# A change to a kernel

A Trainium2 kernel in raw Bass. Each change is traced through the code before it is run; then its result is given, and at the end why.

## The inputs

The reference program's inputs, by name, type and shape:

~~~text
L0_attn_u: float32 [4, 1024, 256]
L0_attn_in_w: float32 [256, 768]
L0_attn_in_b: float32 [768]
L0_attn_short_w: float32 [768, 3]
L0_attn_short_b: float32 [768]
L0_attn_mlp_w1: float32 [3, 64]
L0_attn_mlp_b1: float32 [64]
L0_attn_mlp_w2: float32 [64, 64]
L0_attn_mlp_b2: float32 [64]
L0_attn_mlp_w3: float32 [64, 64]
L0_attn_mlp_b3: float32 [64]
L0_attn_mlp_wo: float32 [64, 256]
L0_attn_freq: float32 [1, 64]
L0_attn_filt_bias: float32 [256]
L0_attn_out_w: float32 [256, 256]
L0_attn_out_b: float32 [256]
L0_ffn_w1: float32 [1024, 256]
L0_ffn_b1: float32 [1024]
L0_ffn_w2: float32 [256, 1024]
L0_ffn_b2: float32 [256]
L0_c: float32 [4, 256]
L0_wmod: float32 [256, 1536]
L1_attn_Wq: float32 [256, 1024]
L1_attn_Wk: float32 [256, 256]
L1_attn_Wv: float32 [256, 256]
L1_attn_Wo: float32 [1024, 256]
L1_ffn_Wr: float32 [256, 8]
L1_ffn_br: float32 [8]
L1_ffn_W1: float32 [8, 256, 256]
L1_ffn_b1: float32 [8, 256]
L1_ffn_W2: float32 [8, 256, 256]
L1_ffn_b2: float32 [8, 256]
L1_c: float32 [4, 256]
L1_wmod: float32 [256, 1536]
~~~

## The kernel

This version passes the check below. Parts that the changes do not touch are left out, as marked.

~~~python
from contextlib import ExitStack
import numpy as np
import concourse.bass as bass
from concourse import mybir
F32 = mybir.dt.float32
F32R = mybir.dt.float32r
U32 = mybir.dt.uint32
ALU = mybir.AluOpType
ACT = mybir.ActivationFunctionType
AX = mybir.AxisListType.X
P = 128
B, L, D = 4, 1024, 256
NT = L // P
ND = D // P
HALF = 512
NHALF = L // HALF
EPS = 1e-5
S = 256
NB = L // S
ST = S // P
# ... lines 21 to 38 left out
BLOCKS = tuple((0, j) for j in range(4)) + tuple((1, j) for j in range(8))
# ... lines 40 to 56 left out
        rows = [(u + 2, n - 8)] if n >= 8 else []
    return [(w, i) for w, i in rows if w < HEADS]
EXPERTS, TOPK = 8, 2
# ... lines 60 to 73 stand in the diff
        "q_loaded0": 160, "sum_loaded": 256, "inverse_stored": 256, "inverse_loaded": 256, "rope_stored1": 48,
        "k_loaded0": 48, "w1_loaded0": 16, "w1_loaded1": 16, "expert_loaded0": 48, "expert_loaded1": 48,
        "x_next_loaded": 16, "l0_loaded": 112}
SETUP = -1
MADE = {"mod_picked": 1, "var_done": 2, "rstd_done": 2, "hrow_done": 8, "hT_done": 4, "h_lo_done": 4}
# ... lines 79 to 82 left out
def shape_constants():
# ... lines 84 to 86 left out
    fwd = np.concatenate([np.cos(ang), np.sin(ang)], axis=1)
    fwd = fwd.reshape(2, ST, P, 2 * S).transpose(2, 0, 1, 3)
    inv = np.concatenate([np.sin(ang[S:]), -np.cos(ang[S:]), np.cos(ang[S:]) + np.sin(ang[S:])], axis=1).T / S
    inv = inv.reshape(3 * ST, P, S).transpose(1, 0, 2)
# ... lines 91 to 96 left out
    decay = np.exp(-t * np.abs(deltas)).reshape(NT, P, D).transpose(1, 0, 2)
# ... lines 98 to 103 left out
    return {"fwd": c(fwd), "inv": c(inv), "zT": c(z.T), "decay": c(decay), "rope": c(rope)}
def adaln_hyena_binffn_gqa_moe(nc, d, out, gate_scratch, kf_scratch, q_scratch, k_scratch, inverse_scratch, scratch):
    es = ExitStack()
    with es:
        def sb(name, shape, dt=F32, stack=es):
            return stack.enter_context(nc.sbuf_tensor(name, shape, dt))
# ... lines 110 to 117 left out
        mrow = sb("mrow", [P, L])
        wr = sb("wr", [P, 2, ND, EXPERTS], F32R)
        br = sb("br", [1, EXPERTS])
# ... lines 121 to 127 stand in the diff
        alpha1 = sb("alpha1", [P, NH1])
        rows = sb("rows", [P, 2, D])
        alpha2 = sb("alpha2", [P, D])
# ... lines 131 to 134 left out
        terms, gates, escale = mix[:, 0:3, :], mix[:, 4:8, :], mix[:, 3:9:5, :]
# ... lines 136 to 147 left out
        work = sb("work", [P, 4, HALF])
# ... lines 149 to 152 left out
        with ExitStack() as a:
# ... lines 154 to 156 left out
            out_w = sb("out_w", [P, ND, D], F32, a)
            fwd = sb("fwd", [P, ST, 2 * S], F32, a)
            with ExitStack() as ak:
                inv = sb("inv", [P, 3 * ST, S], F32, ak)
                Kf = sb("Kf", [P, NB, 3, ST * D], F32, ak)
                with ExitStack() as a0:
                    fwd_old = sb("fwd_old", [P, ST, 2 * S], F32, a0)
                    kern = sb("kern", [P, NT, D], F32, a0)
                    decay = sb("decay", [P, NT, D], F32, a0)
                    w2T = sb("w2T", [P, NH1, D], F32, a0)
# ... lines 167 to 172 stand in the diff
                    wr_raw = sb("wr_raw", [P, ND, EXPERTS], F32, a0)
                    cT = sb("cT", [P, 2, ND, B], F32, a0)
                    grow = sb("grow", [B, 2, 2 * D], F32, a0)
                    ones = sb("ones", [P, P], F32, a0)
                with ExitStack() as a1:
                    x1 = sb("x1", [P, L], F32, a1)
                    x0 = sb("x0", [P, ND, L], F32, a1)
                    vx = sb("vx", [P, ND, L], F32, a1)
                    vrow = sb("vrow", [P, NT, D], F32, a1)
                    Ya = sb("Ya", [P, NB - 1, 3, ST * D], F32, a1)
# ... lines 183 to 187 left out
                       rope[:, :, :].rearrange("p c n -> p (c n)")[:, 0:QKV]]
            three = lambda flat: flat[:, 0:3 * ST * D].rearrange("p (k n) -> p k n", k=3)
# ... lines 190 to 195 stand in the diff
        with ExitStack() as a:
            with ExitStack() as a3:
# ... lines 198 to 254 left out
        def load_next(dma, h):
            cols = slice(h * HALF, (h + 1) * HALF)
            one = flat_split(2 * h + 1)[32:HD]
            for half in (0, HD):
                dma(qhh[half:half + HD, 1, cols].bitcast(F32), one[:, 0:2])\
                    .then_inc(q_loaded(1)[0] if h else s["next_loaded"], 16)
            dma(q2[0:HD, 1, cols].bitcast(F32), one[:, 2:4])\
                .then_inc(q2_loaded(1)[0] if h else s["next_loaded"], 16)
        ps = es.enter_context(nc.psum_tensor("ps", [P, 8, HALF], F32))
        weights_stored = sem("weights_stored")
        stored = sem("stored")
# ... lines 266 to 272 stand in the diff
                 "q_loaded0",
                 "q_loaded1", "q_loaded2", "q2_loaded0", "q2_loaded1", "k_loaded0", "k_loaded1", "v_done", "nm_done", "nmr_done", "m_loaded0",
# ... lines 275 to 277 left out
                 "expert_loaded0", "expert_loaded1", "egelu_done", "x_done"]
# ... lines 279 to 282 left out
        freed = [sem(f"freed{i}") for i in range(8)]
        now = {"batch": SETUP}
        def at(name, n):
            if now["batch"] == SETUP:
                return s[name], n
            return s[name], n + MADE.get(name, 0) + now["batch"] * EACH.get(name, 0)
# ... lines 289 to 299 left out
                return at("low_pool", len(POOL_LOW) * u + POOL_LOW.index((c, j)) + 1)
            return at("low_dve", len(DVE_LOW) * u + DVE_LOW.index((c, j)) + 1)
# ... lines 302 to 308 stand in the diff
            if j == 1:
                return at("prod_done", 1)
            return at("re_read", 1)
# ... lines 312 to 315 left out
        class Banks:
# ... lines 317 to 321 left out
            def take(self, pe, key, n=1, until=None, at=None, counted=True):
                if at is None:
                    while self.at % n:
                        self.at += 1
                    b = self.low + self.at % (8 - self.low)
                    self.at += n
                else:
                    b = at
                for q in range(b, b + n):
                    if self.owner[q] is not None:
                        pe.wait_ge(*self.owner[q])
                self.uses[b] += counted
                if until is None:
                    self.frees[b] += 1
                    until = (freed[b], self.frees[b])
                for q in range(b, b + n):
                    self.owner[q] = until
                self.chunk[self.batch, key] = (b, self.uses[b])
                return b
# ... lines 341 to 346 left out
        bk = Banks()
# ... lines 348 to 356 left out
        def _(pe):
# ... lines 358 to 384 left out
            def gate(layer):
# ... lines 386 to 391 left out
            def filtered(layer):
# ... lines 393 to 397 left out
                for h in range(NHALF):
                    b = bk.take(pe, ("filter", layer, h), at=h)
                    w = fw1[:, :] if layer == 0 else fw23[:, layer - 1, :]
                    src = zT if layer == 0 else sine
# ... lines 402 to 420 left out
            gate(0)
# ... lines 422 to 424 left out
            b = bk.take(pe, ("alpha2",), at=GATE_BANK[1])
# ... lines 426 to 430 left out
            for t in range(0, NT, 2):
                b = bk.take(pe, ("kern", t), until=at("kern_done", t // 2 + 1), at=(6, 7, 0, 1)[t // 2])
                for u in range(2):
                    i = mm(ps[:, b, u * D:(u + 1) * D], sine[:, (t + u) * P:(t + u + 1) * P], fwo[:, :],
# ... lines 435 to 441 stand in the diff
                for dt in range(ND):
                    b = bk.take(pe, ("ln", k, h, dt), until=at("hT_done", (k * NHALF + h) * ND + dt + 1),
                                at=(2, 3, 5, 4)[2 * h + dt] if now["batch"] == SETUP else None)
                    for u in range(4):
                        t = 4 * h + u
                        if dt == 0:
                            pe.wait_ge(*at("hrow_done", k * NT + t + 1))
# ... lines 449 to 452 left out
            for m in range(1, NB):
# ... lines 454 to 535 left out
            def slot(u, n):
                cols = BLOCKS[n] + columns(u, *BLOCKS[n])
# ... lines 538 to 564 left out
            def gated_rows(dt):
                pe.wait_ge(*at("vx_done", dt + 1))
# ... lines 567 to 572 left out
            def up_rows(n, e):
                for h in range(NHALF):
                    b = bk.take(pe, ("up", n, h), until=at("conv_done", n + 1), at=(2 * n + 4 * (n // 4)) % 8 + h)
                    split_mm(ps[:, b, :], lambda a, q: in_w[:, a, q, e * P:(e + 1) * P],
                             lambda a, q: hT[:, a, q, h * HALF:(h + 1) * HALF], ND).then_inc(ready[b], 1)
            def spectra(j):
                pe.wait_ge(*at("vrow_done", NHALF * (ND - 1) + j // 2 + 1))
                b = bk.take(pe, ("vf", j), 3, at=VBANK[j],
                            until=spectrum_read(j))
                for c in range(2):
                    for f in range(ST):
                        for q in range(ST):
                            i = mm(ps[:, b + c, f * D:(f + 1) * D], fwd[:, q, (ST * c + f) * P:(ST * c + f + 1) * P],
                                   vrow[:, ST * j + q, :], start=q == 0, stop=q == ST - 1)
                    if c == 0:
                        i.then_inc(s["re_done"], 1)
# ... lines 589 to 601 stand in the diff
                        i = mm(ps[:, b, u * S:(u + 1) * S], Yf[blk][:, q // ST, cols], inv[:, q, :],
                               start=q == 0, stop=q == 3 * ST - 1)
                    if u:
# ... lines 605 to 610 stand in the diff
                        for q in range(ND):
                            i = mm(ps[:, b, u * D:(u + 1) * D], x0[:, q, (t + u) * P:(t + u + 1) * P], out_w[:, q, :],
                                   start=q == 0, stop=q == ND - 1)
                    i.then_inc(ready[b], 1)
            def turn_first():
                b = bk.take(pe, ("first",), until=at("first_hi", 1))
                pe.wait_ge(*at("hrow_done", LN_MOE * NT + 1))
# ... lines 618 to 620 left out
            def route():
                pe.wait_ge(*at("first_lo", 1))
                b = bk.take(pe, ("router",))
                split_mm(ps[0:1, b, 0:EXPERTS], lambda a, q: first[:, a, q:q + 1], lambda a, q: wr[:, a, q, :], ND)\
                    .then_inc(ready[b], 1)
            def first_layer(k, h):
                pe.wait_ge(*at("w1_split", k + 1))
# ... lines 628 to 631 left out
            def second_layer(t):
                b = bk.take(pe, ("moe2", t))
# ... lines 634 to 639 left out
            for bi in range(B):
                begin(bi)
                pe.wait_ge(*at("h_lo_done", 0))
                if bi:
                    pe.wait_ge(*at("l0_loaded", 0))
# ... lines 645 to 647 left out
                    up_rows(n, e)
                gated_rows(1)
# ... lines 650 to 657 stand in the diff
                inverse(3)
                normed(LN_FFN, 0)
                long_out(1)
                for h in range(NHALF):
                    h_ready(LN_FFN, h)
                    for n in range(NH1):
                        if (h, n) == (0, FFN_TURN):
                            normed(LN_FFN, 1)
                        b = bk.take(pe, ("ffn1", h, n), until=at("gelu_done", h * NH1 + n + 1))
# ... lines 667 to 669 left out
                for t in range(0, NT, 2):
                    b = bk.take(pe, ("ffn2", t))
# ... lines 672 to 745 left out
        def _(act):
# ... lines 747 to 749 left out
            for dst, src in ((fw1[:, :], d["L0_attn_mlp_w1"]), (fb[:, 3:4], d["L0_attn_freq"])):
                load(dst, src, allow_slow_non_contiguous=True).then_inc(s["loaded_first"], 16)
# ... lines 752 to 772 left out
            A(alpha2[:, :], ps[:, b, 0:D], ACT.Copy, scale=1.0 / HID).then_inc(freed[b], 1)
# ... lines 774 to 776 left out
            def normed(k, h, mod):
                for dt in range(ND):
# ... lines 779 to 784 left out
                    A(hT[:, 0, dt, h * HALF:(h + 1) * HALF], ps[:, b, :], ACT.Identity, **args)\
                        .then_inc(s["hT_done"], 1)
            copy_spectrum(0)
            act.wait_ge(*at("mod_picked", 1))
# ... lines 789 to 808 left out
            def exps(u, c, j):
                n = NBLK * u + 4 * c + j
                lo, hi = max(c * HALF, j * P), (c + 1) * HALF
                b = bk.wait(act, ("cols", u, c, j))
# ... lines 813 to 840 left out
            for bi in range(B):
                begin(bi)
                act.wait_ge(*at("tap_made", 1))
                for n, e in enumerate(E_ORDER):
                    if n == 5:
                        gated_rows(0)
                    dst = tapped(e)
                    for h in range(NHALF):
                        b = bk.wait(act, ("up", n, h))
                        A(dst[:, h * HALF:(h + 1) * HALF], ps[:, b, :], ACT.Identity, scale=short_w[:, e, 2:3],
                          bias=tap_b[:, e:e + 1]).then_inc(s["tap_done"], 1)
# ... lines 852 to 857 left out
                act.wait_ge(*at("mod_picked", 1))
# ... lines 859 to 904 left out
                for h in range(NHALF):
                    normed(LN_MOE, h, modb[:, 1, 2:4])
                    for k in range(TOPK):
                        if h == 0:
                            act.wait_ge(*at(f"expert_loaded{k}", 16 * 3))
                        for n in range(ND):
                            b = bk.wait(act, ("moe1", k, h, n))
                            A(geT[:, k * ND + n, h * HALF:(h + 1) * HALF], ps[:, b, :], ACT.Gelu,
                              bias=b1e[:, k, n:n + 1]).then_inc(s["egelu_done"], 1)
# ... lines 914 to 917 left out
        def _(dve):
            begin(SETUP)
            V = nc.vector
            def modulation(layer):
                b = bk.wait(dve, ("modT", layer))
                V.tensor_copy(modT[:, layer, :, :, :].rearrange("p k t b -> p (k t b)"), ps[:, b, 0:4 * ND * B])\
                    .then_inc(freed[b], 1)
# ... lines 925 to 927 left out
            def copy_gate(layer):
                b = bk.wait(dve, ("gate", layer))
                V.tensor_copy(grow[:, layer, :], ps[0:B, b, :]).then_inc(freed[b], 1)
            def bound_gate(layer):
# ... lines 932 to 939 left out
                V.tensor_tensor(grow[:, layer, :], gabs, gsgn, ALU.mult).then_inc(s["gate_rows"], 1)
                dve.drain()
            def angles(layer):
# ... lines 943 to 947 left out
                for h in range(NHALF):
                    b = bk.wait(dve, ("filter", layer, h))
                    V.tensor_scalar(ang[:, h * HALF:(h + 1) * HALF], ps[0:FILT, b, :], fb[:, layer:layer + 1],
                                    fb[:, 3:4], ALU.add, ALU.mult).then_inc(freed[b], 1)
# ... lines 952 to 959 left out
                V.scalar_tensor_tensor(out=ang[:, :], in0=turn[:, :], scalar=-TWO_PI_LO, in1=ang[:, :],
                                       op0=ALU.mult, op1=ALU.add)
# ... lines 962 to 964 left out
            def mix_spectrum(m):
# ... lines 966 to 968 left out
                V.tensor_tensor(Kf[:, m, 1, :], ps[:, b, :], Kf[:, m, 2, :], ALU.add).then_inc(s["kf_mixed"], 1)
# ... lines 970 to 973 left out
            copy_gate(0)
            dve.wait_ge(*at("loaded_rows", 16))
# ... lines 976 to 984 stand in the diff
                    dve.wait_ge(*at("x_loaded", 16))
                for q in (t, t + 1):
                    V.bn_stats(stat[:, q, :], x[:, q, :])
            def stats(src, tiles):
                for t in tiles:
                    V.bn_stats(stat[:, t, :], src[:, t, :])
            def normed(k, h, src):
# ... lines 992 to 996 left out
                V.tensor_scalar(var[:, four], mv[:, four, 1], EPS, None, ALU.add).then_inc(s["var_done"], 1)
                dve.wait_ge(*at("rstd_done", k * NHALF + h + 1))
                for t in range(4 * h, 4 * h + 4):
                    V.tensor_scalar(hrow[:, t, :], src[:, t, :], mv[:, t, 0:1], rstd[:, t:t + 1],
                                    ALU.subtract, ALU.mult).then_inc(s["hrow_done"], 1)
            def h_low(k, h):
                for dt in range(ND):
                    n = (k * NHALF + h) * ND + dt
                    cols = slice(h * HALF, (h + 1) * HALF)
                    dve.wait_ge(*at("hT_done", n + 1))
# ... lines 1007 to 1014 left out
            def pick_first(bi):
                V.tensor_copy(modn[:, :, :].rearrange("p k t -> p (k t)"),
                              modT[:, 0, 0:2, :, :].rearrange("p k t b -> p (k t) b")[:, :, bi:bi + 1]
                              .rearrange("p n b -> p (n b)")).then_inc(s["mod_picked"], 1)
# ... lines 1019 to 1022 left out
            for h in range(NHALF):
                four = slice(4 * h, 4 * h + 4)
                V.tensor_scalar(var[:, four], mv[:, four, 1], EPS, None, ALU.add).then_inc(s["var_done"], 1)
            pick_first(0)
            for h in range(NHALF):
                dve.wait_ge(*at("rstd_done", h + 1))
                for t in range(4 * h, 4 * h + 4):
                    V.tensor_scalar(hrow[:, t, :], x[:, t, :], mv[:, t, 0:1], rstd[:, t:t + 1],
                                    ALU.subtract, ALU.mult).then_inc(s["hrow_done"], 1)
# ... lines 1032 to 1044 left out
            dve.wait_ge(*at("loaded", 16 * NLOADED))
            split([wr[:, a, :, :] for a in range(2)], wr_raw[:, :, :])
            mix_spectrum(3)
            def add_to_x(name, h, gate, bias=0, norm_follows=True, tiles=None):
                if bias:
                    dve.wait_ge(*at("bias_added", NHALF * (bias - 1) + h + 1))
# ... lines 1051 to 1056 stand in the diff
                    V.tensor_tensor(x[:, t:t + 2, :], x[:, t:t + 2, :], tmp[:, r, :, :], ALU.add)
                    if norm_follows:
                        dve.drain()
                        stats(x, (t, t + 1))
                dve.drain()
            def rotate(k):
                cols = slice(0, HALF) if (k % 2 if k >= 4 else k // 2) == 0 else slice(HALF, L)
                for e in range(2):
                    b = bk.wait(dve, ("rope", k, e))
                    V.tensor_tensor(turned(k)[:, 2 * e:2 * e + 2, :], ps[:, b, :].unsqueeze(1).broadcast_to([P, 2, HALF]),
                                    rope[:, :, cols], ALU.mult).then_inc(s["rope_a"], 1)
            def turn_and_add(k):
# ... lines 1069 to 1071 left out
                V.tensor_tensor(r[:, 1, :], r[:, 1, :], r[:, 2, :], ALU.add).then_inc(s["rope_done_dve"], 1)
# ... lines 1073 to 1077 left out
            def row_maxima(u, i):
# ... lines 1079 to 1081 left out
                V.tensor_tensor_reduce(out=v, in0=v, in1=mrow[:, L - n:L], scale=1.0, scalar=-3e38, op0=ALU.add,
                                       op1=ALU.max, accum_out=mx[:, u % 2, i:i + 1]).then_inc(freed[b], 1)
            def negate(u):
                dve.drain()
                V.tensor_scalar(nm[:, u % 2, :], mx[:, u % 2, :], -1.0, None, ALU.mult).then_inc(s["nm_done"], 1)
# ... lines 1087 to 1100 left out
            def spectrum(j):
                return ps[:, VBANK[j]:VBANK[j] + 3, :]
            def multiply(j, i, dst):
                if j == i:
                    bk.wait(dve, ("vf", j))
                    v = spectrum(j)
                    dve.wait_ge(*at("re_copied", j + 1))
                    V.tensor_tensor(v[:, 2, :], work[:, 3, :], v[:, 1, :], ALU.add)
                    dve.drain()
                return V.tensor_tensor(dst, spectrum(j), Kf[:, i - j, :, :], ALU.mult)
            def measure(c):
# ... lines 1112 to 1114 left out
                V.tensor_scalar(var[:, 2 * c:2 * c + 2], mv[:, 2 * c:2 * c + 2, 1], EPS, None, ALU.add)\
                    .then_inc(s["var_moe"], 1)
            def normalise(c):
                dve.wait_ge(*at("rstd_moe", c + 1))
                for t in (2 * c, 2 * c + 1):
                    V.tensor_scalar(hrow[:, t, :], x[:, t, :], mv[:, t, 0:1], rstd[:, t:t + 1],
                                    ALU.subtract, ALU.mult).then_inc(s["hrow_done"], 1)
            def split_expert(k):
                dve.wait_ge(*at(f"w1_loaded{k}", 16))
                split([w1s[:, k, a, :, :] for a in range(2)], w1e[:, k, :, :], s["w1_split"])
            def measure_next():
                dve.wait_ge(*at("x_next_loaded", 16))
                stats(xn, range(NT))
                dve.drain()
                for t in range(NT):
# ... lines 1130 to 1143 stand in the diff
                V.tensor_copy(modb[:, :, :, :].rearrange("p l k t -> p (l k t)"),
                              modT[:, :, :, :, :].rearrange("p l k t b -> p (l k t) b")[:, :, bi:bi + 1]
                              .rearrange("p n b -> p (n b)")).then_inc(s["mod_picked"], 1)
                for n, e in enumerate(E_ORDER):
                    dst = tapped(e)
                    b = bk.wait(dve, ("up", n, 1)) - 1
                    u = ps[:, b:b + 2, :].rearrange("p a n -> p (a n)")
                    dve.wait_ge(*at("tap_done", NHALF * (n + 1)))
                    dve.wait_ge(*at("edge_done", n + 1))
                    V.scalar_tensor_tensor(out=dst[:, 1:L], in0=u[:, 0:L - 1], scalar=short_w[:, e, 1:2],
                                           in1=dst[:, 1:L], op0=ALU.mult, op1=ALU.add)
                    dve.drain()
# ... lines 1156 to 1183 stand in the diff
                        if (h, n) == (0, FFN_LOW):
                            h_low(LN_FFN, 1)
                        m = h * NH1 + n
                        cols = slice(h * HALF, (h + 1) * HALF)
                        dve.wait_ge(*at("gelu_done", m + 1))
                        if m >= ACT_HIGH:
                            V.tensor_copy(gT[:, 0, n, cols], gfull[:, m % 4, :])
                            dve.drain()
                        V.tensor_tensor(gT[:, 1, n, cols], gfull[:, m % 4, :], gT[:, 0, n, cols].bitcast(F32),
                                        ALU.subtract).then_inc(s["g_lo_done"], 1)
                add_to_x("ffn2", 0, escale[:, 0, :], bias=2)
                normed(LN_ATT, 0, x)
                add_to_x("ffn2", 1, escale[:, 0, :], bias=2, tiles=(4,))
                h_low(LN_ATT, 0)
                add_to_x("ffn2", 1, escale[:, 0, :], bias=2, tiles=(6,))
# ... lines 1199 to 1243 left out
                V.tensor_tensor(score[:, :], ps[0:1, b, 0:EXPERTS], br[:, :], ALU.add).then_inc(freed[b], 1)
# ... lines 1245 to 1260 left out
                if bi + 1 < B:
                    pick_first(bi + 1)
                    for h in range(NHALF):
                        dve.wait_ge(*at("rstd_next", h + 1))
                        for t in range(4 * h, 4 * h + 4):
                            V.tensor_scalar(hrow[:, t, :], xn[:, t, :], mv[:, t, 0:1], rstd[:, t:t + 1],
                                            ALU.subtract, ALU.mult).then_inc(s["hrow_done"], 1)
# ... lines 1268 to 1274 left out
                dve.drain().then_inc(s["x_done"], 1)
        @block.gpsimd
        def _(pool):
            begin(SETUP)
            G = nc.gpsimd
# ... lines 1280 to 1289 left out
            def normed(k, h):
                four = slice(4 * h, 4 * h + 4)
                pool.wait_ge(*at("var_done", k * NHALF + h + 1))
                G.tensor_tensor(rstd[:, four], var[:, four], neghalf[:, four], ALU.pow).then_inc(s["rstd_done"], 1)
            pool.wait_ge(*at("loaded", 16 * NLOADED))
# ... lines 1295 to 1307 left out
            def add_bias(h, n):
# ... lines 1309 to 1311 left out
                q.then_inc(s["bias_added"], 1)
            def normed_then_bias(k, h, n):
                normed(k, h)
                pool.wait_ge(*at("hrow_done", k * NT + 4 * h + 4))
# ... lines 1316 to 1323 left out
            def rotate(k):
# ... lines 1325 to 1327 left out
                G.tensor_tensor(r[:, 1, :], r[:, 1, :], r[:, 2, :], ALU.add).then_inc(s["rope_done"], 1)
# ... lines 1329 to 1335 left out
            for bi in range(B):
                begin(bi)
                pool.drain().then_inc(s["tap_made"], 1)
                for n, e in enumerate(E_ORDER):
                    pool.wait_ge(*at("tap_done", NHALF * n + 1))
                    v = tapped(e)[:, 0:2]
                    G.tensor_tensor(v, v, edge[:, e, :], ALU.add).then_inc(s["edge_done"], 1)
                    if n in (2, 4):
                        pool.wait_ge(*at("conv_done", n))
                        dt = n // 4
                        G.tensor_tensor(vx[:, dt, :], vx[:, dt, :], tapped(ND + dt), ALU.mult).then_inc(s["vx_done"], 1)
                pool.wait_ge(*at("gates_loaded", 16))
                G.tensor_tensor(terms[:, 0, :], rows[:, 0, :], gates[:, 0, :], ALU.mult)
# ... lines 1349 to 1361 stand in the diff
                for h in range(NHALF):
                    normed(LN_ATT, h)
                G.memset(causal[:, :].bitcast(F32), 0.0)
                pool.drain()
                G.affine_select(out=causal[:, :], in_=causal[:, :].bitcast(F32), compare_op=ALU.is_ge, fill=MASKED, base=0,
                                pattern=[[1, P]], channel_multiplier=-1).then_inc(s["causal_made"], 1)
                G.memset(vhi[:, :, :, HD:HD + 1].bitcast(F32), 1.0)
                G.memset(vlo[:, :, :, HD:HD + 1].bitcast(F32), 0.0)
                pool.drain()
                G.memset(k2[HD:HD + 1, :, :].bitcast(F32), 1.0)
# ... lines 1372 to 1385 left out
                for c in range(NT // 2):
                    two = slice(2 * c, 2 * c + 2)
                    pool.wait_ge(*at("var_moe", c + 1))
                    G.tensor_tensor(rstd[:, two], var[:, two], neghalf[:, two], ALU.pow).then_inc(s["rstd_moe"], 1)
# ... lines 1390 to 1397 left out
                G.tensor_tensor(b2e[:, 0, :], b2e[:, 0, :], b2e[:, 1, :], ALU.add)
                pool.drain()
                G.tensor_tensor(terms[:, 2, :], b2e[:, 0, :], escale[:, 1, :], ALU.mult)
                pool.drain()
                pool.wait_ge(*at("hrow_done", (LN_MOE + 1 + (bi + 1 < B)) * NT))
# ... lines 1403 to 1405 left out
        def _(sp):
            begin(SETUP)
            dma = nc.sync.dma_start
            for dst, src in ((zT, d["zT"]), (fb[:, 0:1], d["L0_attn_mlp_b1"])):
                dma(dst, src, allow_slow_non_contiguous=True).then_inc(s["loaded_filter"], 16)
            for dst, src in ((fw23[:, 0, :], d["L0_attn_mlp_w2"]), (fb[:, 1:2], d["L0_attn_mlp_b2"]),
                             (fw23[:, 1, :], d["L0_attn_mlp_w3"]), (fb[:, 2:3], d["L0_attn_mlp_b3"]),
                             (fwo[:, :], d["L0_attn_mlp_wo"])):
# ... lines 1414 to 1427 stand in the diff
            for q in range(ND):
                dma(qkv_raw[q], d["wqkv"][:, q, :]).then_inc(s["loaded_qkv"], 16)
            sp.wait_ge(*at("sgn_done", 2))
            dma(x[:, :, :], d["x"][0].rearrange("(t p) n -> p t n", p=P)).then_inc(s["x_loaded"], 16)
            for dst, src in loads:
                dma(dst, src, allow_slow_non_contiguous=True).then_inc(s["loaded"], 16)
# ... lines 1434 to 1437 left out
            for dst, src in ((wo[:, :, :], d["wo"]), (rope[:, :, :], d["rope"])):
                dma(dst, src).then_inc(s["loaded_late"], 16)
# ... lines 1440 to 1442 left out
            sp.wait_ge(*at("gate_rows", 2))
            dma(gate_scratch, grow[:, :, :].rearrange("b l n -> b (l n)")).then_inc(s["gate_stored"], 16)
            sp.wait_ge(*at("kf_mixed", NB))
            dma(kf_scratch, Kf[:, :, :, :].rearrange("p m k n -> p (m k n)")).then_inc(weights_stored, 16)
            sp.wait_ge(*at("gate_stored", 16))
            for bi in range(B):
                begin(bi)
                if bi:
                    sp.wait_ge(stored, 16 * bi)
                    dma(x[:, :, :], d["x"][bi:bi + 1, :, :].rearrange("a (t p) n -> p (a t) n", p=P))\
                        .then_inc(s["x_loaded"], 16)
                dma(gates[:, :, :].rearrange("p k n -> p (k n)"),
                    gate_scratch[bi:bi + 1, :].broadcast_to([P, 4 * D])).then_inc(s["gates_loaded"], 16)
# ... lines 1456 to 1458 left out
                def load_key(g, cols, done):
                    one = k_scratch[g * 32:(g + 1) * 32, :, cols]
                    dma(khl[0:HD, g % 2, cols].bitcast(F32), one[:, 0:2]).then_inc(done, 16)
                    dma(khl[HD:P, g % 2, cols].bitcast(F32), one[:, 2:4]).then_inc(done, 16)
                    dma(k2[0:HD, g % 2, cols].bitcast(F32), one[:, 0:2]).then_inc(done, 16)
# ... lines 1464 to 1478 left out
                def spread_inverse(u):
# ... lines 1480 to 1485 left out
                    dma(rb[:, :], inverse_scratch[r:r + 1, :].broadcast_to([HD, L])).then_inc(s["inverse_loaded"], 16)
# ... lines 1487 to 1490 left out
                for h, cols in enumerate(half_of):
                    sp.wait_ge(*at("rope_lo", 2 * h + 1))
                    dma(khl[0:HD, 0, cols].bitcast(F32), key[h][:, 0:2]).then_inc(s[f"first_rows{h}"], 16)
                    dma(khl[HD:P, 0, cols].bitcast(F32), key[h][:, 2:4]).then_inc(s[f"first_rows{h}"], 16)
# ... lines 1495 to 1498 left out
                for h, cols in enumerate(half_of):
                    dma(k2[0:HD, 0, cols].bitcast(F32), key[h][:, 0:2]).then_inc(s["first_cols"], 16)
                    dma(q2[0:HD, 0, cols].bitcast(F32), query[h][:, 2:4]).then_inc(s["first_cols"], 16)
# ... lines 1502 to 1540 left out
                for k, one in enumerate(chosen):
                    for dst, src in ((w2e[:, k, :, :], d["W2"][one].rearrange("e p q n -> p (e q) n")),
                                     (b1e[:, k, :], d["b1"][one].rearrange("e p q -> p (e q)")),
                                     (b2e[:, k, :], d["b2"][one, :].broadcast_to([P, D]))):
                        dma(dst, src, allow_slow_non_contiguous=True).then_inc(s[f"expert_loaded{k}"], 16)
                bk.wait(sp, ("out1", NT - 2))
                sp.wait_ge(weights_stored, 16 * 4)
                if bi + 1 < B:
                    for dst, src in ([(flat[n].bitcast(F32), scratch[n]) for n in flat]
# ... lines 1550 to 1552 left out
                        dma(dst, src).then_inc(s["l0_loaded"], 16)
                    sp.wait_ge(*at("l0_loaded", 16 * 7))
                sp.wait_ge(*at("x_done", 1))
# ... lines 1556 to 1559 left out
def layouts(v):
    g = {n: np.ascontiguousarray(v[n]) for n in v}
    tiles = lambda a, n: np.ascontiguousarray(a.reshape(n, P, -1).transpose(1, 0, 2))
    cols = lambda a: np.ascontiguousarray(a.reshape(-1, P).T)
# ... lines 1564 to 1566 left out
    for n in ("L0_attn_mlp_b1", "L0_attn_mlp_b2", "L0_attn_mlp_b3", "L0_attn_freq"):
        o[n] = g[n].reshape(FILT, 1)
# ... lines 1569 to 1572 left out
    o["out_w"] = tiles(g["L0_attn_out_w"], ND)
    o["wo"] = tiles(g["L1_attn_Wo"], HEADS * HD // P)
    o["wr"] = tiles(g["L1_ffn_Wr"], ND)
    o["L1_ffn_br"] = g["L1_ffn_br"].reshape(1, EXPERTS)
# ... lines 1577 to 1583 stand in the diff
    halves = lambda w, n: w.reshape(D, n, HD // 2, 2).transpose(0, 1, 3, 2).reshape(D, n, HD)
    q = halves(g["L1_attn_Wq"], HEADS).reshape(D, KV, GQ, 2, HD // 2).transpose(0, 1, 3, 2, 4).reshape(D, -1)
    k = halves(g["L1_attn_Wk"], KV).reshape(D, KV, 2, HD // 2).transpose(0, 2, 1, 3).reshape(D, -1)
    o["wqkv"] = tiles(np.concatenate([q, k, g["L1_attn_Wv"]], axis=1), ND)
    o["W1"] = np.ascontiguousarray(g["L1_ffn_W1"].reshape(EXPERTS, ND, P, D).transpose(0, 2, 1, 3))
    o["W2"] = np.ascontiguousarray(g["L1_ffn_W2"].reshape(EXPERTS, ND, P, D).transpose(0, 2, 1, 3))
    o["b1"] = np.ascontiguousarray(g["L1_ffn_b1"].reshape(EXPERTS, ND, P).transpose(0, 2, 1))
    o["b2"] = g["L1_ffn_b2"]
    o["cT"] = np.ascontiguousarray(np.stack([g["L0_c"].T, g["L1_c"].T]).reshape(2, ND, P, B).transpose(2, 0, 1, 3))
# ... lines 1593 to 1614 left out
~~~

## The check

Each version is built for the chip and then run in the instruction-level simulator with its race detector on. The run must end, and the outputs must be finite and agree with the reference within bounds. A version can fail by a data race, a semaphore race, a deadlock, NaN or inf, wrong values, a read of memory that it has not written, or a refusal by the build. The simulator fills memory that was never written with NaN and refuses most reads of bytes that still belong to an earlier tile. The race detector takes semaphore waits and drains, with what follows from them, as order. Queue order serves between TensorE's matmuls and transposes, except in the row-tile case below; on another engine it does not order a compute instruction's write after an earlier compute instruction's read, whatever the distance. It also counts as data races, when nothing orders them, two engines on one PSUM bank and 32-partition quadrant, reads included; two matmuls from different row tiles of one tiling mode into one bank and quadrant; and two Pool instructions in which different Q7 cores both read or both write the same 16 partitions, the cores being counted from each operand's start partition. A wait on an engine's compute instruction covers its earlier compute instructions. Most reads of SBUF or PSUM bytes last written under another tensor's name are refused, padding included.

## Change 1, to the kernel above

~~~diff
--- before.py
+++ after.py
@@ -60,14 +60,14 @@
 E_ORDER = (4, 2, 5, 3, 0, 1)
 VBANK = (0, 3, 0, 3)
 LN_FFN, LN_ATT, LN_MOE, LN_NEXT = range(4)
-NLOADED = 11
+NLOADED = 10
 EACH = {"re_done": 4, "pv_done": 192, "tap_done": 12, "vrow_done": 4, "re_copied": 4, "hT_done": 16,
         "gelu_done": 16, "rope_hi": 10, "v_copied": 4, "rest_stored0": 32, "next_loaded": 48, "rest_stored1": 32,
         "q_loaded1": 160, "q2_loaded1": 128, "nmr_done": 16, "exp_done": 192, "o_done": 32, "egelu_done": 8,
-        "mod_picked": 2, "conv_done": 6, "vx_done": 2, "y_dve": 7, "prod_done": 3, "re_read": 1, "yv_done": 4,
+        "mod_picked": 2, "conv_done": 6, "vx_done": 2, "y_dve": 7, "prod_done": 3, "re_read": 2, "yv_done": 4,
         "var_done": 4, "rstd_done": 4, "var_moe": 4, "rstd_moe": 4, "first_hi": 1, "first_lo": 1, "var_next": 1, "rstd_next": 2, "hrow_done": 32, "h_lo_done": 16, "g_lo_done": 16, "rope_a": 20, "rope_done_dve": 1,
         "rope_lo": 10, "nm_done": 16, "low_dve": 80, "inverse_done": 16, "oT_done": 16, "top_done": 1,
-        "w1_split": 2, "x_done": 1, "tap_made": 1, "edge_done": 6, "gates_mixed": 1, "bias_added": 6, "y_pool": 3,
+        "w1_split": 2, "x_done": 1, "tap_made": 1, "edge_done": 6, "gates_mixed": 1, "out_scaled": 1, "bias_added": 6, "y_pool": 2,
         "causal_made": 1, "rope_done": 9, "v_done": 4, "low_pool": 112, "x_loaded": 16,
         "gates_loaded": 16, "first_rows0": 64, "first_cols": 64, "first_rows1": 64, "m_loaded0": 128,
         "q_loaded2": 160, "k_loaded1": 96, "m_loaded1": 128, "rope_stored0": 48, "q2_loaded0": 112,
@@ -121,7 +121,6 @@
         in_b = sb("in_b", [P, INNER // P])
         short_w = sb("short_w", [P, INNER // P, 3])
         short_b = sb("short_b", [P, INNER // P])
-        filt_b = sb("filt_b", [P, ND])
         tap_b = sb("tap_b", [P, INNER // P])
         edge = sb("edge", [P, INNER // P, 2])
         ffn_b1 = sb("ffn_b1", [P, NH1])
@@ -167,6 +166,7 @@
                     fw1 = sb("fw1", [EMB, FILT], F32, a0)
                     fw23 = sb("fw23", [FILT, 2, FILT], F32, a0)
                     fwo = sb("fwo", [FILT, D], F32, a0)
+                    filt_row = sb("filt_row", [1, D], F32, a0)
                     fb = sb("fb", [FILT, 4], F32, a0)
                     ang = sb("ang", [FILT, L], F32, a0)
                     sine = sb("sine", [FILT, L], F32, a0)
@@ -190,6 +190,7 @@
             Yf = [Ya[:, i, :, :] for i in range(NB - 1)] + [three(spare[:, :])]
             made = {(1, 1): work[:, 0:3, :], (1, 2): three(hrow[:, :, :].rearrange("p t n -> p (t n)")),
                     (1, 3): three(spare[:, 3 * ST * D:]), (2, 2): work[:, 0:3, :]}
+            made[2, 3] = made[1, 2]
             with ExitStack() as a2:
                 gfull = sb("gfull", [P, 4, HALF], F32, a2)
                 gT = sb("gT", [P, 2, NH1, L], F32R, a2)
@@ -266,7 +267,7 @@
         names = ["loaded", "loaded_filter", "loaded_first", "loaded_layers", "loaded_c", "loaded_windows", "loaded_mod0", "loaded_mod1", "loaded_in", "loaded_qkv", "loaded_w1", "loaded_w2", "loaded_rows", "const_made", "filter_angle",
                  "filter_sine", "kern_done", "kf_copied", "kf_mixed", "re_done", "re_copied", "re_read", "abs_done", "silu_done", "gate_rows", "gate_stored",
                  "mod_picked", "x_loaded", "x_next_loaded", "gates_loaded", "gates_mixed", "var_moe", "rstd_moe", "first_hi", "first_lo", "var_next", "rstd_next", "var_done",
-                 "rstd_done", "hrow_done", "hT_done", "bias_added", "tap_made", "tap_done", "edge_done", "conv_done", "vx_done",
+                 "rstd_done", "hrow_done", "hT_done", "bias_added", "out_scaled", "tap_made", "tap_done", "edge_done", "conv_done", "vx_done",
                  "vrow_done", "prod_done", "y_dve", "y_pool", "yv_done", "gelu_done", "g_lo_done", "h_lo_done",
                  "w1_split", "sgn_done", "raw_used", "qkv_split", "loaded_late", "l0_loaded", "rope_a", "rope_done", "rope_done_dve", "rope_hi",
                  "rope_lo", "rest_stored0", "rest_stored1", "rope_stored0", "rope_stored1", "first_rows0", "first_rows1", "first_cols", "next_loaded",
@@ -302,7 +303,9 @@
         def spectrum_read(j):
             if j == 1:
                 return at("prod_done", NB - 1)
-            return at("y_dve", (NB, None, NB + 2, NB + 3)[j])
+            if j == 2:
+                return at("re_read", 2)
+            return at("y_dve", NB + 1 if j == 0 else NB + 3)
         def copy_read(j):
             if j == 0:
                 return at("y_dve", 1)
@@ -435,7 +438,7 @@
                            start=True, stop=True)
                 i.then_inc(ready[b], 1)
             gate(1)
-            pe.wait_ge(*at("loaded_windows", 16 * 3))
+            pe.wait_ge(*at("loaded_windows", 16 * 4))
             pe.wait_ge(*at("kern_done", NT // 2))
             kernel_spectrum(0)
             def normed(k, h):
@@ -589,13 +592,10 @@
                 i.then_inc(ready[b], 1)
             def inverse(blk):
                 ip, u = blk // 2, blk % 2
-                if blk == 1:
-                    pe.wait_ge(*at("y_pool", 1))
-                else:
-                    pe.wait_ge(*at("y_dve", (1, None, NB + 1, NB + 3)[blk]))
+                pe.wait_ge(*at("y_dve", (1, 3, NB + 2, NB + 3)[blk]))
                 for dt in range(ND):
                     if u == 0:
-                        bk.take(pe, ("y", ip, dt), at=(6, 0)[ip] + dt)
+                        bk.take(pe, ("y", ip, dt), at=(6, 0)[ip] + dt, until=at("yv_done", ND * ip + dt + 1))
                     b = bk.held(("y", ip, dt))
                     for q in range(3 * ST):
                         cols = slice(q % ST * D + dt * P, q % ST * D + (dt + 1) * P)
@@ -605,6 +605,7 @@
                         i.then_inc(ready[b], 1)
             def long_out(h):
                 pe.wait_ge(*at("yv_done", ND * (h + 1)))
+                pe.wait_ge(*at("out_scaled", 1))
                 for t in range(4 * h, 4 * h + 4, 2):
                     b = bk.take(pe, ("out0", t), at=6 + t // 2 if h == 0 else None)
                     for u in range(2):
@@ -650,8 +651,8 @@
                 spectra(0)
                 spectra(1)
                 inverse(0)
+                inverse(1)
                 spectra(2)
-                inverse(1)
                 spectra(3)
                 long_out(0)
                 inverse(2)
@@ -976,9 +977,12 @@
             V.reduce_sum(alpha1[:, :], w1rows[:, :, :], AX, apply_absolute_value=True)
             modulation(1)
             V.tensor_scalar(alpha1[:, :], alpha1[:, :], 1.0 / D, None, ALU.mult)
-            dve.wait_ge(*at("loaded_windows", 16 * 3))
+            dve.wait_ge(*at("loaded_windows", 16 * 4))
             for t in range(0, NT, 2):
                 b = bk.wait(dve, ("kern", t))
+                if t == 2:
+                    dve.drain()
+                    V.tensor_tensor(kern[0:1, 0, :], kern[0:1, 0, :], filt_row[:, :], ALU.add)
                 V.tensor_tensor(kern[:, t:t + 2, :], ps[:, b, :].rearrange("p (t n) -> p t n", t=2),
                                 decay[:, t:t + 2, :], ALU.mult).then_inc(s["kern_done"], 1)
                 if t == 0:
@@ -1051,6 +1055,12 @@
                 for t in tiles or range(4 * h, 4 * h + 4, 2):
                     b = bk.wait(dve, (name, t))
                     r = (t // 2) % 2
+                    if gate is None:
+                        V.tensor_tensor(x[:, t:t + 2, :], x[:, t:t + 2, :],
+                                        ps[:, b, :].rearrange("p (t n) -> p t n", t=2), ALU.add).then_inc(freed[b], 1)
+                        dve.drain()
+                        stats(x, (t, t + 1))
+                        continue
                     V.tensor_tensor(tmp[:, r, :, :], ps[:, b, :].rearrange("p (t n) -> p t n", t=2),
                                     gate.unsqueeze(1).broadcast_to([P, 2, D]), ALU.mult).then_inc(freed[b], 1)
                     dve.drain()
@@ -1130,14 +1140,11 @@
                     V.bn_aggr(mv[:, t, :], stat[:, t, :])
                 dve.drain()
                 V.tensor_scalar(var[:, :], mv[:, :, 1], EPS, None, ALU.add).then_inc(s["var_next"], 1)
-            def skip_and_gate(ip):
+            def gate_rows(ip):
                 for dt in range(ND):
                     b = bk.wait(dve, ("y", ip, dt))
                     cols = slice(ip * HALF, (ip + 1) * HALF)
-                    V.scalar_tensor_tensor(out=vx[:, dt, cols], in0=vx[:, dt, cols], scalar=filt_b[:, dt:dt + 1],
-                                           in1=ps[:, b, :], op0=ALU.mult, op1=ALU.add).then_inc(freed[b], 1)
-                    dve.drain()
-                    V.tensor_tensor(x0[:, dt, cols], vx[:, dt, cols], x0[:, dt, cols], ALU.mult)\
+                    V.tensor_tensor(x0[:, dt, cols], ps[:, b, :], x0[:, dt, cols], ALU.mult)\
                         .then_inc(s["yv_done"], 1)
             for bi in range(B):
                 begin(bi)
@@ -1156,28 +1163,32 @@
                     V.scalar_tensor_tensor(out=dst[:, 2:L], in0=u[:, 0:L - 2], scalar=short_w[:, e, 0:1],
                                            in1=dst[:, 2:L], op0=ALU.mult, op1=ALU.add).then_inc(s["conv_done"], 1)
                 dve.wait_ge(*at("gate_stored", 16))
-                for i in range(NB):
+                multiply(0, 0, Yf[0]).then_inc(s["y_dve"], 1)
+                multiply(0, 1, Yf[1]).then_inc(s["y_dve"], 1)
+                multiply(1, 1, made[1, 1]).then_inc(s["prod_done"], 1)
+                dve.drain()
+                V.tensor_tensor(Yf[1], Yf[1], made[1, 1], ALU.add).then_inc(s["y_dve"], 1)
+                for i in (2, 3):
                     multiply(0, i, Yf[i]).then_inc(s["y_dve"], 1)
-                for i in range(1, NB):
+                for i in (2, 3):
                     multiply(1, i, made[1, i]).then_inc(s["prod_done"], 1)
+                gate_rows(0)
+                multiply(2, 2, made[2, 2]).then_inc(s["re_read"], 1)
                 dve.wait_ge(*at("y_pool", 1))
-                multiply(2, 2, made[2, 2]).then_inc(s["re_read"], 1)
-                multiply(2, 3, spectrum(2))
-                skip_and_gate(0)
-                dve.wait_ge(*at("y_pool", 2))
+                multiply(2, 3, made[2, 3]).then_inc(s["re_read"], 1)
                 dve.drain()
                 V.tensor_tensor(Yf[2], Yf[2], made[2, 2], ALU.add).then_inc(s["y_dve"], 1)
                 multiply(3, 3, spectrum(3))
-                dve.wait_ge(*at("y_pool", 3))
-                V.tensor_tensor(Yf[3], Yf[3], spectrum(2), ALU.add).then_inc(s["y_dve"], 1)
+                dve.wait_ge(*at("y_pool", 2))
+                V.tensor_tensor(Yf[3], Yf[3], made[2, 3], ALU.add)
                 dve.drain()
                 V.tensor_tensor(Yf[3], Yf[3], spectrum(3), ALU.add).then_inc(s["y_dve"], 1)
                 dve.wait_ge(*at("gates_mixed", 1))
-                add_to_x("out0", 0, gates[:, 0, :], bias=1)
+                add_to_x("out0", 0, None, bias=1)
                 normed(LN_FFN, 0, x)
-                skip_and_gate(1)
+                gate_rows(1)
                 h_low(LN_FFN, 0)
-                add_to_x("out0", 1, gates[:, 0, :], bias=1)
+                add_to_x("out0", 1, None, bias=1)
                 normed(LN_FFN, 1, x)
                 for h in range(NHALF):
                     for n in range(NH1):
@@ -1349,13 +1360,17 @@
                 G.tensor_tensor(terms[:, 1, :], rows[:, 1, :], gates[:, 1, :], ALU.mult)
                 G.tensor_tensor(escale[:, 0, :], alpha2[:, :], gates[:, 1, :], ALU.mult)
                 G.tensor_scalar(escale[:, 1, :], gates[:, 3, :], 1.0 / TOPK, 0.0, ALU.mult, ALU.add)
+                if bi:
+                    pool.wait_ge(*at("l0_loaded", 0))
+                G.tensor_tensor(out_w[:, :, :], out_w[:, :, :], gates[:, 0, :].unsqueeze(1).broadcast_to([P, ND, D]),
+                                ALU.mult).then_inc(s["out_scaled"], 1)
                 pool.drain().then_inc(s["gates_mixed"], 1)
                 pool.wait_ge(*at("x_loaded", 16))
                 for h in range(NHALF):
                     add_bias(h, 0)
-                for i in range(1, NB):
+                for i in range(2, NB):
                     pool.wait_ge(*at("prod_done", i))
-                    pool.wait_ge(*at("y_dve", i + 1))
+                    pool.wait_ge(*at("y_dve", i + 2))
                     G.tensor_tensor(Yf[i], Yf[i], made[1, i], ALU.add).then_inc(s["y_pool"], 1)
                 for h in range(NHALF):
                     normed_then_bias(LN_FFN, h, 1)
@@ -1414,14 +1429,14 @@
                 dma(dst, src, allow_slow_non_contiguous=True).then_inc(s["loaded_layers"], 16)
             w1T = x[:, :, :].rearrange("p t n -> p (t n)")
             dma(w1T, d["w1T"].rearrange("p q n -> p (q n)")).then_inc(s["loaded_w1"], 16)
-            for dst, src in ((decay[:, :, :], d["decay"]), (fwd[:, :, :], d["fwd"][:, 0]),
+            for dst, src in ((filt_row[:, :], d["filt_b"]), (decay[:, :, :], d["decay"]), (fwd[:, :, :], d["fwd"][:, 0]),
                              (fwd_old[:, :, :], d["fwd"][:, 1])):
                 dma(dst, src).then_inc(s["loaded_windows"], 16)
             dma(w1rows[:, :, :], d["L0_ffn_w1"]).then_inc(s["loaded_rows"], 16)
             loads = [(wr_raw[:, :, :], d["wr"]),
                      (inv[:, :, :], d["inv"]), (out_w[:, :, :], d["out_w"]),
                      (br[:, :], d["L1_ffn_br"]), (in_b[:, :], d["in_b"]),
-                     (short_w[:, :, :], d["short_w"]), (short_b[:, :], d["short_b"]), (filt_b[:, :], d["filt_b"]),
+                     (short_w[:, :, :], d["short_w"]), (short_b[:, :], d["short_b"]),
                      (ffn_b1[:, :], d["ffn_b1"]), (rows[:, 0, :], d["L0_attn_out_b"].partition_broadcast(P)),
                      (rows[:, 1, :], d["L0_ffn_b2"].partition_broadcast(P))]
             assert len(loads) == NLOADED
@@ -1577,7 +1592,7 @@
     o["in_b"] = cols(g["L0_attn_in_b"])
     o["short_w"] = tiles(g["L0_attn_short_w"], INNER // P)
     o["short_b"] = cols(g["L0_attn_short_b"])
-    o["filt_b"] = cols(g["L0_attn_filt_bias"])
+    o["filt_b"] = g["L0_attn_filt_bias"].reshape(1, D)
     o["ffn_b1"] = cols(g["L0_ffn_b1"])
     o["L0_attn_out_b"] = g["L0_attn_out_b"]
     o["L0_ffn_b2"] = g["L0_ffn_b2"]
~~~

### Trace

1. Hunks, in order.
- Constants: NLOADED 11 to 10, re_read 2, out_scaled 1 (new), y_pool 2.
- filt_b leaves; filt_row [1, D] joins stack a0.
- made[2, 3] names the bytes of made[1, 2] (hrow).
- names: "out_scaled".
- spectrum_read: j=2 now re_read 2, j=0 y_dve 5, j=3 y_dve 7.
- PE: loaded_windows 64; inverse waits y_dve (1, 3, 6, 7); the y banks are freed by yv_done; long_out waits out_scaled; inverse(1) comes before spectra(2).
- DVE: kern row 0 gains filt_row; add_to_x gets a gate-None arm; skip_and_gate becomes gate_rows; the products are reordered.
- Pool: scales out_w by gate 0; adds only Yf[2] and Yf[3].
- SP and layouts: filt_b is loaded as a row.

2. Load counts. `loads` now lists wr_raw, inv, out_w, br, in_b, short_w, short_b, ffn_b1 and two rows: 10, equal to NLOADED. The windows loop has four DMAs, 64, and both printed waits use 16 * 4.

3. Space and overlay of filt_row. With NH1 = 8 (gelu_done 16 over two halves) and FILT at most 128, a0 holds fwd_old 4, kern 8, decay 8, w2T 8, ang 4, sine 4, grow 4 KiB, plus fwo, filt_row and small pieces of about 1 KiB each: under 46 KiB. Stack a1 holds x1 4, x0 8, vx 8, vrow 8, Ya 18: 46 KiB. So a1 sets the peak and the added 1 KiB costs nothing. Does the 1 KiB shift put grow under an earlier writer? grow moves from about 38 to 39 KiB, inside Ya (28 to 46) both times, and DVE passes `dve.wait_ge(*at("gate_stored", 16))` before its first write to Ya.

4. The bias fold. The old code added filt_b * vx to the long convolution of that same vx, so adding the bias at lag 0 of the filter is the same function, since the transform is linear. Lag 0 is partition 0, tile 0: `kern[0:1, 0, :]`. At t == 2 a drain stands between the t=0 write and the read-modify-write, filt_row arrived with the 64, and the t=2 multiply that raises kern_done to 2 follows on the same engine. PE waits kern_done 4, which covers the earlier add. Both operands are in SBUF from partition 0, so quadrants agree. Who reads kern earlier is not among the printed lines.

5. y_dve count by hand. mul(0,0) 1; mul(0,1) 2; Yf[1] sum 3; mul(0,2) 4; mul(0,3) 5; Yf[2] sum 6; last Yf[3] sum 7. EACH says 7. inverse waits 1, 3, 6, 7 for blocks 0 to 3, each matching the final write of that block. prod_done: (1,1), (1,2), (1,3) = 3. re_read: (2,2), (2,3) = 2. y_pool: Yf[2], Yf[3] = 2.

6. Spectrum banks. Spectrum 0 in banks 0-2 is last read by mul(0,3), y_dve 5, which spectra(2) awaits. Spectrum 1 in banks 3-5 is last read at prod_done 3, which spectra(3) awaits. Spectrum 2 is last read by mul(2,3), re_read 2; inverse(2) takes banks 0 and 1 after that. Spectrum 3 is held until y_dve 7, after the final sum reads it. No bank has two engines on it unordered here.

7. The work[:, 3, :] copy. copy_read gives y_dve 1, prod_done 1, re_read 1 for j = 0, 1, 2; each is raised by the multiply behind the drain that follows the read of work[:, 3, :]. All three remain the first increments of their kind.

8. Does work[:, 0:3, :] hold across its two uses? made[1,1] is written, drained, and read by the Yf[1] sum. mul(2,2) overwrites it, with Pool no longer involved. On the write after read: multiply with j == i executes `dve.drain()` before the product, and that drain lies between.

9. hrow reuse. mul(1,2) writes it; Pool reads it for Yf[2] and raises y_pool 1; DVE waits that before mul(2,3) writes it. A drain follows, then the Yf[3] sum reads it, then another drain, then normed(LN_FFN, 0) rewrites hrow. Is mul(2,3) visible to the Yf[3] sum? The drain before the Yf[2] sum stands between.

10. Pool loop: i=2 waits prod_done 2 and y_dve 4; i=3 waits prod_done 3 and y_dve 5. Those are mul(1,2), mul(0,2), mul(1,3), mul(0,3). DVE adds to Yf[2] after y_pool 1, to Yf[3] after y_pool 2. Ordered both ways.

11. A cycle? PE runs spectra 0, spectra 1, inverse 0, inverse 1, spectra 2. DVE's gate_rows(0) sits after prod_done 3 and needs inverse(1), which needs only y_dve 3, earlier on DVE. mul(2,2) then needs spectra(2), which needs y_dve 5, already raised. spectra(3) needs prod_done 3. long_out(0) needs yv_done 2 and out_scaled. gate_rows(1) needs inverse(3), which needs y_dve 7, earlier on DVE. No wait points forward.

12. y banks. Ownership is yv_done 1, 2 for banks 6, 7 and 3, 4 for banks 0, 1; gate_rows raises yv_done in that order. It no longer increments freed, and take with `until` no longer counts frees, so later freed values agree. long_out(0) takes 6 and 7 behind yv_done.

13. gate_rows operands: one PSUM tensor and one SBUF tensor, legal since VectorE may take one tensor input from PSUM (the Trainium skill, "PSUM — Partial Sum Buffer"). Without the vx intermediate, no drain is owed.

14. out_w scaling. In batch 0 Pool has waited `loaded`; gates_loaded precedes; PE waits out_scaled. The multiply runs over the output column D, as the removed gate did, and terms[0] already carries gate times bias, so x + ps is the same sum. All operands are SBUF. For bi ≥ 1, Pool waits l0_loaded at 112 * bi, the full total. Would out_w be scaled twice? It lies in the first stack `a`, whose space the second `a` takes over, so it must be among the seven reloads; the lines that list them are left out. The previous batch's long_out reads precede that reload, and SP's own l0_loaded wait keeps the total whole.

15. add_to_x with None: the Pool bias is waited through bias_added; the x sum is drained before stats; the loop ends in a drain. tmp is not touched.

16. Weighing. No printed line yields a fault. The riskiest new access is mul(2,3) writing hrow while Pool may still read made[1,2]; `dve.wait_ge(*at("y_pool", 1))` just above closes it. The remaining doubt is the unprinted reload of out_w and any unprinted user of the renumbered counts. The forecast is a pass.

Verdict before the run: it passes the check (chance of passing: 87 in 100).

### Result

The version passed the check. It also gave the right result on a Trainium2 chip.

## Why change 1 passed

A near version failed with a data race:

~~~text
RaceCondition: Single-core race (core 0)
READ(work) without proper synchronization with prior op WRITE(work) which is DVE instruction #120, but this READ is only synchronized with DVE instructions through #119.
Prior Instruction I-18213 : DVE TensorTensor out=[dt.float32@work_set:[[2048, 128], [1, 1536]]] in=[dt.float32@ps_set:[[4096, 128], [1, 1536]], dt.float32@Kf_set:[[6144, 128], [1, 1536]]] op=AluOpType.mult  update:S[re_read]++1
Current Instruction I-18216 : DVE TensorTensor out=[dt.float32@Ya_set+3072:[[4608, 128], [1, 1536]]] in=[dt.float32@Ya_set+3072:[[4608, 128], [1, 1536]], dt.float32@work_set:[[2048, 128], [1, 1536]]] op=AluOpType.add  update:S[y_dve]++1
~~~

From that version to this one:

~~~diff
--- before.py
+++ after.py
@@ -1177,4 +1177,5 @@
                 dve.wait_ge(*at("y_pool", 1))
                 multiply(2, 3, made[2, 3]).then_inc(s["re_read"], 1)
+                dve.drain()
                 V.tensor_tensor(Yf[2], Yf[2], made[2, 2], ALU.add).then_inc(s["y_dve"], 1)
                 multiply(3, 3, spectrum(3))
~~~

It holds because the sum into `Yf[2]` reads `made[2, 2]`, the bytes `work[:, 0:3, :]`, only after the `dve.drain()` printed just above it. `multiply(2, 2, made[2, 2])` writes those bytes on DVE, and only `multiply(2, 3, made[2, 3])` comes between. The drain inside `multiply` runs only when `j == i`, so that call brings none; `dve.wait_ge(*at("y_pool", 1))` waits on Pool and does not cover the DVE write of `made[2, 2]`.

The near version lacks that one line. Its message names the pair: I-18213, which writes `work` and raises `re_read`, and I-18216, which reads `work` and adds into `Ya`, synchronized with DVE only through #119 while the write is #120.

The deciding rule comes from the check and its message: on DVE, queue order does not order the read after the write; a drain or wait does. The Trainium skill, "VectorE: DVE Perf Modes", agrees that a same-engine read-after-write is unsafe unaided, though one intervening DVE op removed it in its measurements, and one stands here. Chip harm from the near version is thus unclear, not run. In the kernel before the change, a `dve.drain()` also stood before this sum.

The trace in hindsight. Steps 8 and 9 came nearest to the deciding place. Step 8 closed the write-after-read on `work[:, 0:3, :]` but did not ask whether `multiply(2, 2, made[2, 2])` is visible to the `Yf[2]` sum. Step 9 quoted the right drain for `made[2, 3]`, where the drain inside `multiply(3, 3, spectrum(3))` also stands before the `Yf[3]` sum; its sole duty is the `work` read. Step 16 ranked the write of `hrow` first; `y_pool` 1 does close it.

Recounted, y_dve 7, prod_done 3, re_read 2, y_pool 2 and the ten loads stand. Step 14 rested on the unprinted reload list for `out_w`; step 4 left unprinted readers of `kern` open. The pass settles both for the simulator, and the right result on the chip agrees.

To carry over. When products and sums are reordered on the Vector engine, take each sum's inputs one by one and find the drain or wait between its producer and the read; a wait on another engine's semaphore need not cover the engine's own last write.
